# A change to a kernel

A Trainium2 kernel in Tile for eight cores. Each change is traced through the code before it is run; then its result is given, and at the end why.

## The inputs

From the reference program:

~~~python
kernel_name = 'mk_seq_preln_d1_jaxref_r4_6d8ef3'
~~~

The reference program's inputs, by name, type and shape, before any split over the cores:

~~~text
L0_attn_x: bfloat16 [8, 512, 512]
L0_attn_Wq: bfloat16 [512, 512]
L0_attn_Wk: bfloat16 [128, 512]
L0_attn_Wv: bfloat16 [128, 512]
L0_attn_memory: bfloat16 [128, 128]
L0_attn_memory_norm: bfloat16 [128, 1]
L0_attn_memory_weight: bfloat16 [1]
L0_ffn_router_w: bfloat16 [16, 512]
L0_ffn_e_bias: bfloat16 [16]
L0_ffn_gate_up_proj: bfloat16 [16, 384, 512]
L0_ffn_down_proj: bfloat16 [16, 512, 192]
L0_ffn_shared_gate_w: bfloat16 [192, 512]
L0_ffn_shared_up_w: bfloat16 [192, 512]
L0_ffn_shared_down_w: bfloat16 [512, 192]
~~~

## The kernel

This version passes the check below. Lines that stand in the diff are not repeated here, as marked.

~~~python
from concourse import bass, mybir
from concourse.masks import make_identity
BF = mybir.dt.bfloat16
F32 = mybir.dt.float32
U32 = mybir.dt.uint32
# ... lines 6 to 11 stand in the diff
def input_shard_spec():
    ax = ("core_a", "core_b", "hbm")
    return {
        "L0_attn_x": (ax, None, None),
        "L0_ffn_gate_up_proj": (ax, None, None),
        "L0_ffn_down_proj": (ax, None, None),
    }
def kernel(tc, ins, outs):
    nc = tc.nc
    out = outs[0]
# ... lines 22 to 56 stand in the diff
            de = dwn[e].rearrange("(b p) i -> p b i", p=128)
            nc.sync.dma_start(out=Dn[:, e], in_=de[:, :, 0:128])
            nc.sync.dma_start(out=Dt[:, :, 64 * e:64 * e + 64], in_=de[:, :, 128:192])
# ... lines 60 to 101 stand in the diff
        ve = cp.tile([128, NST], F32, name="ve")
# ... lines 103 to 233 stand in the diff
                for i in range(2):
                    q = 2 * hf + i
                    V.scalar_tensor_tensor(out=xa[:, 128 * q:128 * (q + 1)], in0=ps[:, i, 0:128],
# ... lines 237 to 276 stand in the diff
            m2 = wp.tile([128, 2], F32, name="m2")
            V.bn_aggr(out=m2[:], in_=bs[:])
            v2 = wp.tile([128, 1], F32, name="v2")
# ... lines 280 to 300 stand in the diff
            th = wp.tile([128, 16], F32, name="th")
            S.activation(out=th[:], in_=lg[:], func=ACT.Tanh, scale=0.5)
            sc = wp.tile([128, 16], F32, name="sc")
            V.tensor_scalar(out=sc[:], in0=th[:], scalar1=0.5, scalar2=0.5, op0=ALU.mult, op1=ALU.add)
            sel = wp.tile([128, 16], F32, name="sel")
            V.tensor_tensor(out=sel[:], in0=sc[:], in1=eb32[:], op=ALU.add)
            mx = wp.tile([128, 8], F32, name="mx")
            ix = wp.tile([128, 8], U32, name="ix")
            V.max_with_indices(out_max=mx[:], out_indices=ix[:], in_=sel[:])
            ixf = wp.tile([128, 4, 1], F32, name="ixf")
            V.tensor_copy(out=ixf[:, :, 0], in_=ix[:, 0:4])
            eq = wp.tile([128, 4, 16], F32, name="eq")
            V.tensor_tensor(out=eq[:], in0=iota[:], in1=ixf[:].to_broadcast([128, 4, 16]), op=ALU.is_equal)
            mk = wp.tile([128, 16], F32, name="mk")
            V.tensor_reduce(out=mk[:], in_=eq[:].rearrange("p a b -> p b a"), axis=AX.X, op=ALU.add)
            cm = wp.tile([128, 16], F32, name="cm")
            sm = wp.tile([128, 1], F32, name="sm")
            V.scalar_tensor_tensor(out=cm[:], in0=mk[:], scalar=1.0, in1=sc[:], op0=ALU.mult, op1=ALU.mult,
                                   accum_out=sm[:])
# ... lines 320 to 330 stand in the diff
            V.tensor_copy(out=cs[:], in_=cps[0:16, :])
            scr = dp.tile([16, 128], BF, name=f"scr{st}")
            nc.sync.dma_start(out=scr[:, :], in_=cs[:])
            cb = wp.tile([128, 24, 128], BF, name="cb")
            nc.sync.dma_start(out=cb[:, 0:16, :], in_=scr[:, :].partition_broadcast(128))
# ... lines 336 to 347 stand in the diff
            tt_ = wp.tile([128, 2, 128], BF, name="tt", bufs=3)
            S.activation(out=tt_[:], in_=gu[:, :, 0, :], func=ACT.Tanh, scale=0.5)
            B = wp.tile([128, 2, 128], BF, name="B", bufs=3)
            ci = pairs[2 * b][1]
            if ci is None:
                V.tensor_scalar(out=B[:], in0=gu[:, :, 1, :], scalar1=0.5, scalar2=None, op0=ALU.mult)
            else:
                V.tensor_tensor(out=B[:], in0=gu[:, :, 1, :], in1=state[("cb", st)][:, ci:ci + 2, :], op=ALU.mult)
            A = wp.tile([128, 2, 128], BF, name="A", bufs=3)
            V.scalar_tensor_tensor(out=A[:], in0=tt_[:], scalar=1.0, in1=gu[:, :, 0, :], op0=ALU.add, op1=ALU.mult)
            h = wp.tile([128, 2, 128], BF, name="h", bufs=4)
            V.tensor_tensor(out=h[:], in0=A[:], in1=B[:], op=ALU.mult)
            state[("h", st, b)] = h
        def moe_dn(st, b):
            if b == 0:
                state[("y", st)] = pp.tile([128, 512], F32, name="y", tag="y")
            y = state[("y", st)]
            h = state.pop(("h", st, b))
            for i in range(2):
                w = pairs[2 * b + i][0]
# ... lines 368 to 412 stand in the diff
~~~

## The check

Each version is built for the chip and then run in the instruction-level simulator with its race detector on. The run must end, and the outputs must be finite and agree with the reference within bounds. A version can fail by a data race, a semaphore race, a deadlock, NaN or inf, wrong values, a read of memory that it has not written, or a refusal by the build. The simulator fills memory that was never written with NaN and refuses most reads of bytes that still belong to an earlier tile. Tile gives a tile its slot at its first write; tiles of one tag take their slots in the order in which the code first writes them, while other ready work may be reordered; a deadlock over slots is found when the kernel is built.

## Change 1, to the kernel above

~~~diff
--- before.py
+++ after.py
@@ -6,6 +6,7 @@
 ALU = mybir.AluOpType
 ACT = mybir.ActivationFunctionType
 AX = mybir.AxisListType
+ET = mybir.EngineType
 PSUM = bass.MemoryType.PSUM
 NST = 4
 EPS = 1e-5
@@ -22,35 +23,37 @@
     x = ins["L0_attn_x"]
     with (
         tc.tile_pool(name="const", bufs=1) as cp,
+        tc.tile_pool(name="work", bufs=2) as wp,
         tc.tile_pool(name="psum", bufs=1, space=PSUM) as pp,
         tc.tile_pool(name="dram", bufs=1, space=bass.MemoryType.DRAM) as dp,
     ):
-        _body(tc, nc, ins, out, x, cp, pp, dp)
-def _body(tc, nc, ins, out, x, cp, pp, dp):
+        _body(tc, nc, ins, out, x, cp, wp, pp, dp)
+def _body(tc, nc, ins, out, x, cp, wp, pp, dp):
     V, S, G, T = nc.vector, nc.scalar, nc.gpsimd, nc.tensor
     E = [cp.tile([128, 8, 1536], BF, name=f"E{j}") for j in range(3)]
-    outg = [dp.tile([8, 128, 512], BF, name=f"outg{s}") for s in range(NST)]
-    with tc.collective(
-        replica_groups=[list(range(8))],
-        shared_outs=[t[:] for t in E] + [t[:, :, :] for t in outg],
-        sems=3 + NST,
-    ) as cc:
-        startup = tc.tile_pool(name="startup", bufs=1)
-        sp = startup.__enter__()
-        wp = sp
+    outg = [dp.tile([8, 128, 512], BF, name=f"outg{s}") for s in range(NST - 1)]
+    outl = cp.tile([128, 8, 512], BF, name="outl")
+    with (
+        tc.collective(
+            replica_groups=[list(range(8))],
+            shared_outs=[t[:] for t in E] + [t[:, :, :] for t in outg] + [outl[:]],
+            sems=3 + NST,
+        ) as cc,
+        tc.manual_schedule(engines={ET.PE, ET.Activation, ET.DVE}),
+    ):
         xin = cp.tile([128, NST, 512], BF, name="xin")
         for st in range(NST):
             nc.sync.dma_start(out=xin[:, st, :], in_=x[0, st * 128:(st + 1) * 128, :])
-        wq = sp.tile([128, 4, 512], BF, name="wq")
-        nc.scalar.dma_start(out=wq[:], in_=ins["L0_attn_Wq"].rearrange("(q p) h -> p q h", p=128))
-        wkv = sp.tile([128, 2, 512], BF, name="wkv")
+        wkv = cp.tile([128, 2, 512], BF, name="wkv")
         nc.scalar.dma_start(out=wkv[:, 0, :], in_=ins["L0_attn_Wk"][:, :])
         nc.scalar.dma_start(out=wkv[:, 1, :], in_=ins["L0_attn_Wv"][:, :])
+        wq = cp.tile([128, 4, 512], BF, name="wq")
+        nc.scalar.dma_start(out=wq[:], in_=ins["L0_attn_Wq"].rearrange("(q p) h -> p q h", p=128))
         gup = ins["L0_ffn_gate_up_proj"]
         dwn = ins["L0_ffn_down_proj"]
-        GU = sp.tile([128, 6, 512], BF, name="GU")
-        Dn = sp.tile([128, 2, 4, 128], BF, name="Dn")
-        Dt = sp.tile([128, 4, 128], BF, name="Dt")
+        GU = cp.tile([128, 6, 512], BF, name="GU")
+        Dn = cp.tile([128, 2, 4, 128], BF, name="Dn")
+        Dt = cp.tile([128, 4, 128], BF, name="Dt")
         for e in range(2):
             ge = gup[e].rearrange("(a r) h -> r a h", a=2)
             nc.sync.dma_start(out=GU[:, 2 * e:2 * e + 2, :], in_=ge[0:128])
@@ -60,42 +63,65 @@
         for e in range(2):
             ge = gup[e].rearrange("(a r) h -> r a h", a=2)
             nc.sync.dma_start(out=GU[64 * e:64 * e + 64, 4:6, :], in_=ge[128:192])
+        dum = cp.tile([128, 1], F32, name="dum")
+        V.memset(dum[:], 0.0)
+        S.activation(out=dum[:], in_=dum[:], func=ACT.Exp)
+        ident = cp.tile([128, 128], BF, name="ident")
+        make_identity(nc, ident[:])
+        id32 = cp.tile([128, 128], F32, name="id32")
+        G.tensor_copy(out=id32[:], in_=ident[:])
+        mhalf = cp.tile([128, 4], F32, name="mhalf")
+        G.memset(mhalf[:], -0.5)
+        ones = cp.tile([128, 128], BF, name="ones")
+        V.memset(ones[:], 1.0)
+        on32 = cp.tile([128, 128], F32, name="on32")
+        V.memset(on32[:], 1.0)
+        wkT = cp.tile([128, 4, 2, 4, 2, 16], BF, name="wkT")
+        G.memset(wkT[:], 0.0)
+        vA = cp.tile([128, 4, 8, 17], BF, name="vA")
+        G.memset(vA[:, :, :, 16:17], 1.0)
+        mwb = cp.tile([128, 1], BF, name="mwb")
+        nc.scalar.dma_start(out=mwb[:], in_=ins["L0_attn_memory_weight"][:].partition_broadcast(128))
         memN = cp.tile([128, 129], BF, name="memN")
         nc.scalar.dma_start(out=memN[:, 0:128], in_=ins["L0_attn_memory"][:, :])
         nc.scalar.dma_start(out=memN[:, 128:129], in_=ins["L0_attn_memory_norm"][:, :])
-        mwb = cp.tile([128, 1], BF, name="mwb")
-        nc.scalar.dma_start(out=mwb[:], in_=ins["L0_attn_memory_weight"][:].partition_broadcast(128))
-        SG = sp.tile([128, 4, 512], BF, name="SG")
+        SG = cp.tile([128, 4, 512], BF, name="SG")
         G.memset(SG[64:128, 2:4, :], 0.0)
-        SD = sp.tile([128, 4, 256], BF, name="SD")
+        SD = cp.tile([128, 4, 256], BF, name="SD")
         G.memset(SD[:, :, 192:256], 0.0)
         for a, nm in ((0, "L0_ffn_shared_gate_w"), (1, "L0_ffn_shared_up_w")):
             nc.sync.dma_start(out=SG[:, a, :], in_=ins[nm][0:128, :])
             nc.sync.dma_start(out=SG[0:64, 2 + a, :], in_=ins[nm][128:192, :])
         nc.sync.dma_start(out=SD[:, :, 0:192], in_=ins["L0_ffn_shared_down_w"].rearrange("(b p) i -> p b i", p=128))
-        rw = sp.tile([128, 512], BF, name="rw")
+        rw = cp.tile([128, 512], BF, name="rw")
         G.memset(rw[:], 0.0)
-        nc.scalar.dma_start(out=rw[0:16, :], in_=ins["L0_ffn_router_w"][:, :])
+        nc.sync.dma_start(out=rw[0:16, :], in_=ins["L0_ffn_router_w"][:, :])
         ebb = cp.tile([128, 16], BF, name="ebb")
-        nc.scalar.dma_start(out=ebb[:], in_=ins["L0_ffn_e_bias"][:].partition_broadcast(128))
-        ident = cp.tile([128, 128], BF, name="ident")
-        make_identity(nc, ident[:])
-        mhalf = cp.tile([128, 4], F32, name="mhalf")
-        G.memset(mhalf[:], -0.5)
-        half = cp.tile([128, 128], BF, name="half")
-        G.memset(half[:], 0.5)
+        nc.sync.dma_start(out=ebb[:], in_=ins["L0_ffn_e_bias"][:].partition_broadcast(128))
         iota = cp.tile([128, 4, 16], F32, name="iota")
         G.iota(iota[:], pattern=[[0, 4], [1, 16]], base=0, channel_multiplier=0, allow_small_or_imprecise_dtypes=True)
-        eb32 = cp.tile([128, 16], F32, name="eb32")
-        V.tensor_copy(out=eb32[:], in_=ebb[:])
-        wt = cp.tile([128, 1], F32, name="wt")
-        S.activation(out=wt[:], in_=mwb[:], func=ACT.Tanh, scale=0.5)
-        wv = cp.tile([128, 1], F32, name="wv")
-        V.tensor_scalar(out=wv[:], in0=wt[:], scalar1=0.5, scalar2=0.5, op0=ALU.mult, op1=ALU.add)
-        w1m = cp.tile([128, 1], F32, name="w1m")
-        V.tensor_scalar(out=w1m[:], in0=wt[:], scalar1=-0.5, scalar2=0.5, op0=ALU.mult, op1=ALU.add)
+        TAGS = ["gu", "y", "gu", "S", "pv", "S"]
+        tpi = [0]
+        def tp_psum(tags):
+            tpi[0] += 1
+            tag = tags[tpi[0] % len(tags)]
+            return pp.tile([128, 4, 128], BF, name="tp", tag=tag, bufs=1 if tag in ("y", "pv") else 2)
+        def tp4(dst, srcs, eng, tags=TAGS):
+            ps = tp_psum(tags)
+            for i, s_ in enumerate(srcs):
+                T.transpose(ps[:, i, :], s_, ident[:])
+            if dst is None:
+                return ps
+            if eng is V:
+                V.tensor_copy(out=dst, in_=ps[:])
+            else:
+                S.copy(out=dst, in_=ps[:])
+        def blk(t, n=4):
+            return [t[:, 128 * k:128 * (k + 1)] for k in range(n)]
+        xT = cp.tile([128, 4, 512], BF, name="xT")
         mv = cp.tile([128, NST, 2], F32, name="mv")
         for st in range(NST):
+            tp4(xT[:, :, st * 128:(st + 1) * 128], blk(xin[:, st, :]), S)
             bs = wp.tile([128, 6], F32, name="bs")
             V.bn_stats(out=bs[:], in_=xin[:, st, :])
             V.bn_aggr(out=mv[:, st, :], in_=bs[:])
@@ -103,131 +129,99 @@
         V.tensor_scalar(out=ve[:], in0=mv[:, :, 1], scalar1=EPS, scalar2=None, op0=ALU.add)
         rs = cp.tile([128, NST], F32, name="rs")
         G.tensor_tensor(out=rs[:], in0=ve[:], in1=mhalf[:], op=ALU.pow)
-        xn32 = sp.tile([128, NST, 512], F32, name="xn32")
-        xnh = sp.tile([128, NST, 512], BF, name="xnh")
-        xnl = sp.tile([128, NST, 512], BF, name="xnl")
+        psk = tp4(None, blk(wkv[:, 0, :]), None)
+        for e in range(2):
+            V.tensor_copy(out=wkT[:, :, e, :, e, :],
+                          in_=psk[:].rearrange("p k (m e d) -> p k m e d", m=4, e=2)[:, :, :, e, :])
+        wvT = cp.tile([128, 4, 128], BF, name="wvT")
+        tp4(wvT[:], blk(wkv[:, 1, :]), S)
+        Dm = cp.tile([128, NST, 128], BF, name="Dm")
         for st in range(NST):
-            V.tensor_scalar(out=xnh[:, st, :], in0=xin[:, st, :], scalar1=mv[:, st, 0:1], scalar2=rs[:, st:st + 1],
-                            op0=ALU.subtract, op1=ALU.mult)
-        for st in range(NST):
-            V.tensor_scalar(out=xn32[:, st, :], in0=xin[:, st, :], scalar1=mv[:, st, 0:1], scalar2=rs[:, st:st + 1],
-                            op0=ALU.subtract, op1=ALU.mult)
-            G.tensor_tensor(out=xnl[:, st, :], in0=xn32[:, st, :], in1=xnh[:, st, :], op=ALU.subtract)
-        ring = [0]
-        TAGS = ["S", "gu", "S", "gu"]
-        def evac(dst, src):
-            ring[0] += 1
-            if ring[0] % 2:
-                V.tensor_copy(out=dst, in_=src)
-            else:
-                S.copy(out=dst, in_=src)
-        tpi = [0]
-        def tp4(dst, srcs):
-            tpi[0] += 1
-            tag = TAGS[tpi[0] % 4]
-            ps = pp.tile([128, 4, 128], BF, name="tp", tag=tag, bufs=2)
-            for i, s_ in enumerate(srcs):
-                T.transpose(ps[:, i, :], s_, ident[:])
-            evac(dst, ps[:])
-        def blk(t, n=4):
-            return [t[:, 128 * k:128 * (k + 1)] for k in range(n)]
+            V.tensor_scalar(out=Dm[:, st, :], in0=ident[:], scalar1=mv[:, st, 0:1], scalar2=None, op0=ALU.mult)
         wqT = cp.tile([128, 4, 4, 128], BF, name="wqT")
         for q in range(4):
-            tp4(wqT[:, q], blk(wq[:, q, :]))
-        wkT = cp.tile([128, 2, 4, 8, 16], BF, name="wkT")
-        G.memset(wkT[:], 0.0)
-        psk = pp.tile([128, 4, 128], BF, name="tp", tag="S", bufs=2)
-        for k in range(4):
-            T.transpose(psk[:, k, :], wkv[:, 0, 128 * k:128 * (k + 1)], ident[:])
-        pskv = psk[:].rearrange("p k (m e d) -> p k m e d", m=4, e=2)
+            tp4(wqT[:, q], blk(wq[:, q, :]), (S, V)[q % 2])
+        Rd = cp.tile([128, NST, 128], F32, name="Rd")
+        for st in range(NST):
+            V.tensor_scalar(out=Rd[:, st, :], in0=id32[:], scalar1=rs[:, st:st + 1], scalar2=None, op0=ALU.mult)
+        nwk = cp.tile([128, 3, 128], BF, name="nwk")
+        ps = pp.tile([128, 3, 128], F32, name="wsk", tag="gu", bufs=2)
         for e in range(2):
             for k in range(4):
-                dst = wkT[:, e, k].rearrange("p (m e) d -> p m e d", e=2)[:, :, e, :]
-                evac(dst, pskv[:, k, :, e, :])
-        wvT = cp.tile([128, 4, 128], BF, name="wvT")
-        tp4(wvT[:], blk(wkv[:, 1, :]))
-        xTh = cp.tile([128, 4, 512], BF, name="xTh")
-        xTl = cp.tile([128, 4, 512], BF, name="xTl")
-        for st in range(NST):
-            tp4(xTh[:, :, st * 128:(st + 1) * 128], blk(xnh[:, st, :]))
-        kT = cp.tile([128, 2, 512], BF, name="kT")
+                T.matmul(ps[:, e, :], lhsT=ones[:], rhs=wkT[:, k, e].rearrange("p m e d -> p (m e d)"),
+                         start=(k == 0), stop=(k == 3))
+        for k in range(4):
+            T.matmul(ps[:, 2, :], lhsT=ones[:], rhs=wvT[:, k, :], start=(k == 0), stop=(k == 3))
+        S.activation(out=nwk[:], in_=ps[:], func=ACT.Copy, scale=-1.0)
+        nwq = cp.tile([128, 4, 128], BF, name="nwq")
+        ps = pp.tile([128, 4, 128], F32, name="wsq", tag="y")
+        for k in range(4):
+            T.matmul(ps[:], lhsT=ones[:], rhs=wqT[:, :, k, :], start=(k == 0), stop=(k == 3))
+        S.activation(out=nwq[:], in_=ps[:], func=ACT.Copy, scale=-1.0)
+        kps = []
         for e in range(2):
             ps = pp.tile([128, 512], F32, name="prj", tag="S", bufs=2)
             for k in range(4):
-                T.matmul(ps[:], lhsT=wkT[:, e, k].rearrange("p h d -> p (h d)"), rhs=xTh[:, k, :],
-                         start=(k == 0), stop=(k == 3))
-            evac(kT[:, e, :], ps[:])
-        vA = cp.tile([128, 4, 8, 17], BF, name="vA")
-        G.memset(vA[:, :, :, 16:17], 1.0)
-        psv = pp.tile([128, 4, 128], F32, name="prjv", tag="gu", bufs=2)
-        for tt in range(4):
-            for k in range(4):
-                T.matmul(psv[:, tt, :], lhsT=xTh[:, k, tt * 128:(tt + 1) * 128], rhs=wvT[:, k, :],
-                         start=(k == 0), stop=(k == 3))
-        V.tensor_scalar(out=vA[:, :, :, 0:16], in0=psv[:].rearrange("p t (h d) -> p t h d", h=8), scalar1=w1m[:, 0:1],
-                        scalar2=None, op0=ALU.mult)
-        for st in range(NST):
-            tp4(xTl[:, :, st * 128:(st + 1) * 128], blk(xnl[:, st, :]))
-        qT = cp.tile([128, 4, 512], BF, name="qT")
-        sgh = cp.tile([128, 4, 512], BF, name="sgh")
-        sgl = cp.tile([128, 4, 512], BF, name="sgl")
-        for q in range(4):
-            ps = pp.tile([128, 512], F32, name="prj", tag="S" if q % 2 else "gu", bufs=2)
-            for k in range(4):
-                T.matmul(ps[:], lhsT=wqT[:, q, k, :], rhs=xTh[:, k, :], start=(k == 0), stop=False)
-            for k in range(4):
-                T.matmul(ps[:], lhsT=wqT[:, q, k, :], rhs=xTl[:, k, :], start=False, stop=(k == 3))
-            S.copy(out=qT[:, q, :], in_=ps[:])
-            mn = wp.tile([128, 512], F32, name="mn")
-            V.tensor_scalar(out=mn[:], in0=ps[:], scalar1=0.0, scalar2=None, op0=ALU.min)
-            ex = wp.tile([128, 512], F32, name="ex")
+                T.matmul(ps[:], lhsT=wkT[:, k, e].rearrange("p m e d -> p (m e d)"), rhs=xT[:, k, :],
+                         start=(k == 0), stop=False)
+            T.matmul(ps[:], lhsT=nwk[:, e, :], rhs=Dm[:].rearrange("p s t -> p (s t)"), start=False, stop=True)
+            kps.append(ps)
+        rsb = cp.tile([128, 512], F32, name="rsb")
+        ps = pp.tile([128, 512], F32, name="rsp", tag="gu", bufs=2)
+        T.matmul(ps[:], lhsT=on32[:], rhs=Rd[:].rearrange("p s t -> p (s t)"), start=True, stop=True)
+        S.copy(out=rsb[:], in_=ps[:])
+        kT = cp.tile([128, 2, 512], BF, name="kT")
+        for e in range(2):
+            V.tensor_tensor(out=kT[:, e, :], in0=kps[e][:], in1=rsb[:], op=ALU.mult)
+        wt = cp.tile([128, 1], F32, name="wt")
+        S.activation(out=wt[:], in_=mwb[:], func=ACT.Tanh, scale=0.5)
+        wv = cp.tile([128, 1], F32, name="wv")
+        V.tensor_scalar(out=wv[:], in0=wt[:], scalar1=0.5, scalar2=0.5, op0=ALU.mult, op1=ALU.add)
+        w1m = cp.tile([128, 1], F32, name="w1m")
+        V.tensor_scalar(out=w1m[:], in0=wt[:], scalar1=-0.5, scalar2=0.5, op0=ALU.mult, op1=ALU.add)
+        vsc = cp.tile([128, NST], F32, name="vsc")
+        V.tensor_scalar(out=vsc[:], in0=rs[:], scalar1=w1m[:, 0:1], scalar2=None, op0=ALU.mult)
+        state = {}
+        def q_mm(st):
+            ss = slice(st * 128, (st + 1) * 128)
+            ps = pp.tile([128, 4, 128], F32, name="q", tag="gu", bufs=2)
+            for q in range(4):
+                for k in range(4):
+                    T.matmul(ps[:, q, :], lhsT=wqT[:, q, k, :], rhs=xT[:, k, ss], start=(k == 0), stop=False)
+                T.matmul(ps[:, q, :], lhsT=nwq[:, q, :], rhs=Dm[:, st, :], start=False, stop=True)
+            q32 = wp.tile([128, 4, 128], F32, name="q32", bufs=1)
+            V.tensor_tensor(out=q32[:], in0=ps[:], in1=rsb[:, ss].unsqueeze(1).to_broadcast([128, 4, 128]),
+                            op=ALU.mult)
+            qT = wp.tile([128, 4, 128], BF, name="qT")
+            V.tensor_copy(out=qT[:], in_=q32[:])
+            state[("q32", st)] = q32
+            state[("qT", st)] = qT
+        def q_sig(st):
+            q32 = state.pop(("q32", st))
+            mn = wp.tile([128, 4, 128], F32, name="mn", bufs=1)
+            V.tensor_scalar(out=mn[:], in0=q32[:], scalar1=0.0, scalar2=None, op0=ALU.min)
+            ex = wp.tile([128, 4, 128], F32, name="ex", bufs=1)
             S.activation(out=ex[:], in_=mn[:], func=ACT.Exp)
-            sg = wp.tile([128, 512], F32, name="sg")
-            V.scalar_tensor_tensor(out=sg[:], in0=ex[:], scalar=-1.0, in1=ps[:], op0=ALU.add, op1=ALU.max)
-            V.tensor_copy(out=sgh[:, q, :], in_=sg[:])
-            G.tensor_tensor(out=sgl[:, q, :], in0=sg[:], in1=sgh[:, q, :], op=ALU.subtract)
-        einc = []
-        for j in range(3):
-            mine = cp.tile([128, 3, 4, 128], BF, name=f"mine{j}")
-            for a in range(2):
-                tp4(mine[:, a], blk(GU[:, 2 * j + a, :]))
-            if j < 2:
-                srcs = [Dn[:, j, b, :] for b in range(4)]
-            else:
-                srcs = [Dt[:, b, :] for b in range(4)]
-            tp4(mine[:, 2], srcs)
-            einc.append(cc.remote_dma_broadcast_einops(
-                E[j][:], mine[:].rearrange("p a b c -> p (a b c)"), remote_sem=cc.sems[j], repeat="R p f -> S p R f"))
-        shw = []
-        for j in range(2):
-            t = cp.tile([128, 3, 4, 128], BF, name=f"shw{j}")
-            for a in range(2):
-                tp4(t[:, a], blk(SG[:, 2 * j + a, :]))
-            tp4(t[:, 2], [SD[:, b, 128 * j:128 * (j + 1)] for b in range(4)])
-            shw.append(t[:].rearrange("p a b c -> p (a b c)"))
-        rT = cp.tile([128, 4, 128], BF, name="rT")
-        tp4(rT[:], blk(rw[:]))
-        for j in range(3):
-            cc.wait_inc(cc.sems[j], einc[j], acquire=[E[j][:]])
-        startup.__exit__(None, None, None)
-        work = tc.tile_pool(name="work", bufs=2)
-        wp = work.__enter__()
-        pairs = [(shw[0], None), (shw[1], None)]
-        for j in range(3):
-            for R in range(8):
-                pairs.append((E[j][:, R, :], j * 8 + R))
-        NB = len(pairs) // 2
-        state = {}
+            state[("ex", st)] = (ex, q32)
+        def q_sig2(st):
+            ex, q32 = state.pop(("ex", st))
+            sg = wp.tile([128, 4, 128], F32, name="sg", bufs=1)
+            V.scalar_tensor_tensor(out=sg[:], in0=ex[:], scalar=-1.0, in1=q32[:], op0=ALU.add, op1=ALU.max)
+            sgh = wp.tile([128, 4, 128], BF, name="sgh", bufs=1)
+            V.tensor_copy(out=sgh[:], in_=sg[:])
+            sgl = wp.tile([128, 4, 128], BF, name="sgl", bufs=1)
+            G.tensor_tensor(out=sgl[:], in0=sg[:], in1=sgh[:], op=ALU.subtract)
+            state[("sg", st)] = (sgh, sgl)
         def xa_stage(st):
-            ss = slice(st * 128, (st + 1) * 128)
+            sgh, sgl = state.pop(("sg", st))
             xa = wp.tile([128, 512], F32, name="xa")
             rd = wp.tile([128, 4], F32, name="rd")
             for hf in range(2):
                 ps = pp.tile([128, 2, 129], F32, name="nd", tag="gu", bufs=2)
                 for i in range(2):
                     q = 2 * hf + i
-                    T.matmul(ps[:, i, :], lhsT=sgh[:, q, ss], rhs=memN[:], start=True, stop=False)
-                    T.matmul(ps[:, i, :], lhsT=sgl[:, q, ss], rhs=memN[:], start=False, stop=True)
+                    T.matmul(ps[:, i, :], lhsT=sgh[:, q, :], rhs=memN[:], start=True, stop=False)
+                    T.matmul(ps[:, i, :], lhsT=sgl[:, q, :], rhs=memN[:], start=False, stop=True)
                 V.reciprocal(out=rd[:, 2 * hf:2 * hf + 2], in_=ps[:, :, 128])
                 V.tensor_scalar(out=rd[:, 2 * hf:2 * hf + 2], in0=rd[:, 2 * hf:2 * hf + 2], scalar1=wv[:, 0:1],
                                 scalar2=None, op0=ALU.mult)
@@ -237,40 +231,46 @@
                                            scalar=rd[:, q:q + 1], in1=xin[:, st, 128 * q:128 * (q + 1)],
                                            op0=ALU.mult, op1=ALU.add)
             state[("xa", st)] = xa
-            state[("x2", st)] = wp.tile([128, 512], F32, name="x2", bufs=3)
-        def qk_stage(st, q, e):
-            ss = slice(st * 128, (st + 1) * 128)
+        def qk(st, i):
+            q, e = i // 2, i % 2
+            qT = state[("qT", st)]
             sp = [pp.tile([128, 2, 512], F32, name="S", tag="S", bufs=2) for _ in range(2)]
-            for tt in range(4):
-                for m in range(4):
-                    rows = slice(32 * m, 32 * m + 32)
-                    T.matmul(sp[m // 2][:, m % 2, tt * 128:(tt + 1) * 128], lhsT=kT[rows, e, tt * 128:(tt + 1) * 128],
-                             rhs=qT[rows, q, ss], start=True, stop=True, tile_position=(32 * m, 0))
-            Ps = []
-            for i in range(2):
-                P = wp.tile([128, 2, 512], BF, name="P", bufs=4)
-                S.activation(out=P[:], in_=sp[i][:], func=ACT.Exp, scale=0.25)
-                Ps.append(P)
-            state[("P", st, q, e)] = Ps
-        def pv_stage(st, q, e):
-            Ps = state.pop(("P", st, q, e))
+            if st == 0:
+                order = [(m, tt) for h in range(2) for tt in range(4) for m in (2 * h, 2 * h + 1)]
+            else:
+                order = [(m, tt) for tt in range(4) for m in range(4)]
+            for m, tt in order:
+                rows = slice(32 * m, 32 * m + 32)
+                T.matmul(sp[m // 2][:, m % 2, tt * 128:(tt + 1) * 128], lhsT=kT[rows, e, tt * 128:(tt + 1) * 128],
+                         rhs=qT[rows, q, :], start=True, stop=True, tile_position=(32 * m, 0))
+            state[("S", st, i)] = sp
+            state[("P", st, i)] = []
+        def ex(st, i, half):
+            P = wp.tile([128, 2, 512], BF, name="P", bufs=4)
+            S.activation(out=P[:], in_=state[("S", st, i)][half][:], func=ACT.Exp, scale=0.25)
+            state[("P", st, i)].append(P)
+        def pv(st, i):
+            q, e = i // 2, i % 2
+            Ps = state.pop(("P", st, i))
+            if i == 0:
+                state[("x2", st)] = wp.tile([128, 512], F32, name="x2", bufs=3)
             if e == 0:
                 state["pv"] = pp.tile([128, 8, 17], F32, name="pv", tag="pv")
-            pv = state["pv"]
+            pvt = state["pv"]
             for m in range(4):
                 h = 2 * m + e
                 for tt in range(4):
-                    T.matmul(pv[:, h, :], lhsT=Ps[m // 2][:, m % 2, tt * 128:(tt + 1) * 128], rhs=vA[:, tt, h, :],
+                    T.matmul(pvt[:, h, :], lhsT=Ps[m // 2][:, m % 2, tt * 128:(tt + 1) * 128], rhs=vA[:, tt, h, :],
                              start=(tt == 0), stop=(tt == 3))
             if e == 1:
                 rc = wp.tile([128, 8, 1], F32, name="rc")
-                V.reciprocal(out=rc[:], in_=pv[:, :, 16:17])
+                V.reciprocal(out=rc[:], in_=pvt[:, :, 16:17])
                 at = wp.tile([128, 8, 16], F32, name="at")
-                V.tensor_tensor(out=at[:], in0=pv[:, :, 0:16], in1=rc[:].to_broadcast([128, 8, 16]), op=ALU.mult)
+                V.tensor_tensor(out=at[:], in0=pvt[:, :, 0:16], in1=rc[:].to_broadcast([128, 8, 16]), op=ALU.mult)
                 fs = slice(128 * q, 128 * (q + 1))
                 V.tensor_tensor(out=state[("x2", st)][:, fs], in0=at[:].rearrange("p h d -> p (h d)"),
                                 in1=state[("xa", st)][:, fs], op=ALU.add)
-        def post_stage(st):
+        def post_a(st):
             x2 = state[("x2", st)]
             bs = wp.tile([128, 6], F32, name="bs")
             V.bn_stats(out=bs[:], in_=x2[:])
@@ -280,21 +280,30 @@
             V.tensor_scalar(out=v2[:], in0=m2[:, 1:2], scalar1=EPS, scalar2=None, op0=ALU.add)
             r2 = wp.tile([128, 1], F32, name="r2")
             G.tensor_tensor(out=r2[:], in0=v2[:], in1=mhalf[:, 0:1], op=ALU.pow)
-            n32 = wp.tile([128, 512], F32, name="n32")
+            state[("ln2", st)] = (m2, r2)
+        def post_b(st):
+            x2 = state[("x2", st)]
+            m2, r2 = state.pop(("ln2", st))
+            nh = wp.tile([128, 512], BF, name="nh", bufs=1)
+            V.tensor_scalar(out=nh[:], in0=x2[:], scalar1=m2[:, 0:1], scalar2=r2[:, 0:1], op0=ALU.subtract,
+                            op1=ALU.mult)
+            n32 = wp.tile([128, 512], F32, name="n32", bufs=1)
             V.tensor_scalar(out=n32[:], in0=x2[:], scalar1=m2[:, 0:1], scalar2=r2[:, 0:1], op0=ALU.subtract,
                             op1=ALU.mult)
-            nh = wp.tile([128, 512], BF, name="nh")
-            V.tensor_copy(out=nh[:], in_=n32[:])
-            nl = wp.tile([128, 512], BF, name="nl")
-            V.tensor_tensor(out=nl[:], in0=n32[:], in1=nh[:], op=ALU.subtract)
+            nl = wp.tile([128, 512], BF, name="nl", bufs=1)
+            G.tensor_tensor(out=nl[:], in0=n32[:], in1=nh[:], op=ALU.subtract)
+            state[("n", st)] = (nh, nl)
+        def post_c(st):
+            nh, nl = state.pop(("n", st))
             ps = pp.tile([128, 8, 128], BF, name="x2tp", tag="gu", bufs=2)
             for i, src in enumerate((nh, nl)):
                 for k in range(4):
                     T.transpose(ps[:, 4 * i + k, :], src[:, 128 * k:128 * (k + 1)], ident[:])
             x2T = wp.tile([128, 8, 128], BF, name="x2T")
-            S.copy(out=x2T[:, 0:4], in_=ps[:, 0:4])
-            V.tensor_copy(out=x2T[:, 4:8], in_=ps[:, 4:8])
+            V.tensor_copy(out=x2T[:], in_=ps[:])
             state[("x2T", st)] = x2T
+        def post_d(st):
+            x2T = state[("x2T", st)]
             lg = pp.tile([128, 16], F32, name="lg", tag="pv")
             for i in range(8):
                 T.matmul(lg[:], lhsT=x2T[:, i, :], rhs=rT[:, i % 4, 0:16], start=(i == 0), stop=(i == 7))
@@ -320,11 +329,12 @@
             V.tensor_scalar(out=sm[:], in0=sm[:], scalar1=1e-20, scalar2=None, op0=ALU.add)
             rr = wp.tile([128, 1], F32, name="rr")
             V.reciprocal(out=rr[:], in_=sm[:])
-            cw = wp.tile([128, 128], BF, name="cw")
-            G.memset(cw[:], 0.0)
+            cw = cws[st % 2]
             V.tensor_scalar(out=cw[:, 0:16].rearrange("p (j r) -> p r j", j=2),
                             in0=cm[:].rearrange("p (r j) -> p r j", j=2), scalar1=rr[:, 0:1], scalar2=0.5,
                             op0=ALU.mult, op1=ALU.mult)
+        def post_e(st):
+            cw = cws[st % 2]
             cps = pp.tile([128, 128], BF, name="ctp", tag="pv")
             T.transpose(cps[:], cw[:], ident[:])
             cs = wp.tile([16, 128], BF, name="cs")
@@ -336,12 +346,18 @@
             nc.sync.dma_start(out=cb[0:64, 16:24, :], in_=scr[0:8, :].partition_broadcast(64))
             nc.sync.dma_start(out=cb[64:128, 16:24, :], in_=scr[8:16, :].partition_broadcast(64))
             state[("cb", st)] = cb
+        shw = [cp.tile([128, 3, 4, 128], BF, name=f"shw{j}") for j in range(2)]
+        pairs = [(shw[j][:].rearrange("p a b c -> p (a b c)"), None) for j in range(2)]
+        for j in range(3):
+            for R in range(8):
+                pairs.append((E[j][:, R, :], j * 8 + R))
+        NB = len(pairs) // 2
         def moe_gu(st, b):
             x2T = state[("x2T", st)]
             gu = pp.tile([128, 2, 2, 128], F32, name="gu", tag="gu", bufs=2)
-            for i in range(2):
-                w = pairs[2 * b + i][0]
-                for a in range(2):
+            for a in range(2):
+                for i in range(2):
+                    w = pairs[2 * b + i][0]
                     for k in range(4):
                         T.matmul(gu[:, i, a, :], lhsT=w[:, a * 512 + k * 128:a * 512 + (k + 1) * 128],
                                  rhs=x2T[:, k, :], start=(k == 0), stop=(k == 3))
@@ -368,45 +384,150 @@
                 T.matmul(y[:], lhsT=h[:, i, :], rhs=w[:, 1024:1536], start=(b == 0 and i == 0),
                          stop=(b == NB - 1 and i == 1))
             if b == NB - 1:
-                o = wp.tile([128, 512], BF, name="o")
+                o = wp.tile([128, 512], BF, name="o", bufs=1)
                 V.tensor_tensor(out=o[:], in0=y[:], in1=state[("x2", st)][:], op=ALU.add)
-                inc = cc.remote_dma_broadcast_einops(outg[st][:, :, :], o[:], remote_sem=cc.sems[3 + st],
-                                                     repeat="R p f -> S R p f")
-                cc.wait_inc(cc.sems[3 + st], inc, acquire=[outg[st][:, :, :]])
-                nc.sync.dma_start(out=out[:, st * 128:(st + 1) * 128, :], in_=outg[st][:, :, :])
-        def attn_steps(st):
-            yield lambda: xa_stage(st)
-            bl = [(q, e) for q in range(4) for e in range(2)]
-            for i in range(len(bl) + 1):
-                def step(i=i):
-                    if i < len(bl):
-                        qk_stage(st, *bl[i])
-                    if i > 0:
-                        pv_stage(st, *bl[i - 1])
-                yield step
-            yield lambda: post_stage(st)
-        def moe_steps(st):
-            D = 2
-            for b in range(NB + D):
-                def step(b=b):
-                    if b < NB:
-                        moe_gu(st, b)
-                    if b >= D:
-                        moe_dn(st, b - D)
-                yield step
-        for f in attn_steps(0):
-            f()
-        for st in range(NST):
-            mo = list(moe_steps(st))
-            at = list(attn_steps(st + 1)) if st + 1 < NST else []
-            na, nm = len(at), len(mo)
-            ia = 0
-            for i, f in enumerate(mo):
-                while ia < na and ia * nm <= i * na:
-                    at[ia]()
-                    ia += 1
+                rows = slice(st * 128, (st + 1) * 128)
+                if st < NST - 1:
+                    og = outg[st][:, :, :]
+                    inc = cc.remote_dma_broadcast_einops(og, o[:], remote_sem=cc.sems[3 + st],
+                                                         repeat="R p f -> S R p f")
+                    cc.wait_inc(cc.sems[3 + st], inc, acquire=[og])
+                    nc.sync.dma_start(out=out[:, rows, :], in_=og)
+                else:
+                    inc = cc.remote_dma_broadcast_einops(outl[:], o[:], remote_sem=cc.sems[3 + st],
+                                                         repeat="R p f -> S p R f")
+                    cc.wait_inc(cc.sems[3 + st], inc, acquire=[outl[:]])
+                    nc.sync.dma_start(out=out[:, rows, :].rearrange("r p f -> p r f"), in_=outl[:])
+        q_mm(0)
+        psv = pp.tile([128, 4, 128], F32, name="prjv", tag="y")
+        for tt in range(4):
+            for k in range(4):
+                T.matmul(psv[:, tt, :], lhsT=xT[:, k, tt * 128:(tt + 1) * 128], rhs=wvT[:, k, :],
+                         start=(k == 0), stop=False)
+            T.matmul(psv[:, tt, :], lhsT=Dm[:, tt, :], rhs=nwk[:, 2, :], start=False, stop=True)
+        qk(0, 0)
+        ex(0, 0, 0)
+        ex(0, 0, 1)
+        for tt in range(4):
+            V.tensor_scalar(out=vA[:, tt, :, 0:16], in0=psv[:, tt, :].rearrange("p (h d) -> p h d", h=8),
+                            scalar1=vsc[:, tt:tt + 1], scalar2=None, op0=ALU.mult)
+        einc = [None] * 3
+        minet = [None] * 3
+        FT = ["gu", "y", "gu"]
+        def exp_w(j, a):
+            if minet[j] is None:
+                minet[j] = cp.tile([128, 3, 4, 128], BF, name=f"mine{j}")
+            mine = minet[j]
+            if a < 2:
+                srcs = blk(GU[:, 2 * j + a, :])
+            elif j < 2:
+                srcs = [Dn[:, j, b, :] for b in range(4)]
+            else:
+                srcs = [Dt[:, b, :] for b in range(4)]
+            tp4(mine[:, a], srcs, V, FT)
+            if a == 2:
+                einc[j] = cc.remote_dma_broadcast_einops(
+                    E[j][:], mine[:].rearrange("p a b c -> p (a b c)"), remote_sem=cc.sems[j],
+                    repeat="R p f -> S p R f")
+                cc.wait_inc(cc.sems[j], einc[j], acquire=[E[j][:]])
+        def shr_w(j, a):
+            if a < 2:
+                tp4(shw[j][:, a], blk(SG[:, 2 * j + a, :]), V, FT)
+            else:
+                tp4(shw[j][:, 2], [SD[:, b, 128 * j:128 * (j + 1)] for b in range(4)], V, FT)
+        rT = cp.tile([128, 4, 128], BF, name="rT")
+        fill = [lambda j=j, a=a: exp_w(j, a) for j in range(3) for a in range(3)]
+        fill.insert(0, lambda: q_sig(0))
+        fill.insert(2, lambda: q_sig2(0))
+        fill.insert(4, lambda: xa_stage(0))
+        fill += [lambda j=j, a=a: shr_w(j, a) for j in range(2) for a in range(3)]
+        fill += [lambda: tp4(rT[:], blk(rw[:]), V, FT)]
+        fill += [lambda: q_mm(1), lambda: q_sig(1), lambda: q_sig2(1)]
+        nf = len(fill)
+        done = 0
+        for i in range(1, 9):
+            if i < 8:
+                qk(0, i)
+                ex(0, i, 0)
+                ex(0, i, 1)
+            lim = (i * nf) // 8
+            while done < lim:
+                fill[done]()
+                done += 1
+            pv(0, i - 1)
+        eb32 = cp.tile([128, 16], F32, name="eb32")
+        V.tensor_copy(out=eb32[:], in_=ebb[:])
+        cws = [cp.tile([128, 128], BF, name=f"cw{i}") for i in range(2)]
+        for t in cws:
+            G.memset(t[:], 0.0)
+        def pieces(st):
+            L = []
+            for i in range(9):
+                L.append((i if i < 8 else None, i - 1 if i else None, st))
+            return L
+        att = []
+        for st in range(1, NST):
+            for i in range(8):
+                att.append((st, i))
+        posts = []
+        stream = []
+        for n, (st, i) in enumerate(att):
+            pre = [lambda st=st, i=i: qk(st, i)]
+            mid0 = [lambda st=st, i=i: ex(st, i, 0)]
+            mid1 = [lambda st=st, i=i: ex(st, i, 1)]
+            tail = []
+            if n > 0:
+                ps_, pi = att[n - 1]
+                tail.append(lambda a=ps_, b=pi: pv(a, b))
+            stream.append([pre, mid0, mid1, tail])
+        def hook(n, f):
+            stream[n][3].append(f)
+        hook(0, lambda: post_a(0))
+        hook(0, lambda: xa_stage(1))
+        hook(1, lambda: post_b(0))
+        hook(2, lambda: post_c(0))
+        hook(2, lambda: post_d(0))
+        hook(3, lambda: post_e(0))
+        for st in (1, 2):
+            base = 8 * (st - 1)
+            hook(base + 4, lambda st=st: q_mm(st + 1))
+            hook(base + 5, lambda st=st: q_sig(st + 1))
+            hook(base + 6, lambda st=st: q_sig2(st + 1))
+            hook(base + 7, lambda st=st: xa_stage(st + 1))
+            hook(base + 8, lambda st=st: post_a(st))
+            hook(base + 9, lambda st=st: post_b(st))
+            hook(base + 10, lambda st=st: post_c(st))
+            hook(base + 11, lambda st=st: post_d(st))
+            hook(base + 12, lambda st=st: post_e(st))
+        fin = [lambda: pv(3, 7), lambda: post_a(3), lambda: post_b(3), lambda: post_c(3), lambda: post_d(3),
+               lambda: post_e(3)]
+        for f in fin:
+            stream.append([[], [], [], [f]])
+        moes = [(st, b) for st in range(NST) for b in range(NB)]
+        D = 2
+        LEAD = 5
+        si = 0
+        def run(item, g=None):
+            pre, m0, m1, tail = item if item else ([], [], [], [])
+            for f in pre + m0:
                 f()
-            while ia < na:
-                at[ia]()
-                ia += 1
-        work.__exit__(None, None, None)
+            if g is not None and g < len(moes):
+                moe_gu(*moes[g])
+            for f in m1 + tail:
+                f()
+            if g is not None and g >= D and g - D < len(moes):
+                moe_dn(*moes[g - D])
+        while si < LEAD:
+            run(stream[si])
+            si += 1
+        rate = 8 / 11
+        acc = 0.0
+        for g in range(len(moes) + D):
+            acc += rate
+            item = None
+            if acc >= 1 and si < len(stream):
+                item = stream[si]
+                si += 1
+                acc -= 1
+            run(item, g)
+        assert si == len(stream)
~~~

### Trace

1. The diff in order.
- Pools: `wp` opens beside `cp`; the `startup` pool goes and its tiles move to `cp`. `outl` [128,8,512] BF is new.
- `tc.manual_schedule(engines={ET.PE, ET.Activation, ET.DVE})` is new.
- Loads are reordered; `ones`, `on32`, `id32` and `wkT` (new layout) are added.
- `tp4` rotates over tags gu, y, S and pv.
- LayerNorm 1 is folded into the projections through `Dm`, `Rd`, `nwk`, `nwq` and `rsb`.
- `q_mm`, `q_sig`, `q_sig2`, `xa_stage`, `qk`, `ex` and `pv` replace the older stages; some `wp` tags go to bufs=1.
- `post_stage` is split into `post_a` to `post_e`; `lg` and `ctp` use tag pv, and `cw` becomes two constant tiles.
- `moe_gu` swaps two loops; the last output goes through `outl`.
- The driver becomes a fill list, a stream with hooks, and `run`.

2. SBUF bytes per partition, since much moved to `cp`. E is 73728, `outl` 8192, `xin` 4096, wkv/wq/GU/Dn/Dt 15360, SG/SD/rw 7168, mine and shw 15360. The remaining `cp` tiles bring the sum to about 148.8 thousand. The `wp` tiles give about 60.9 thousand: cb 12288, P 8192, x2 6144, xa 4096, x2T 4096, the q32 chain 10240, the expert tiles 6656, and others. Small tiles padded to 32 bytes add about 1.8 thousand. The total is near 211500 against about 208 KiB usable, by the Trainium skill's SBUF page. It fits, narrowly.

3. PSUM banks. S is [128,2,512] F32, 4 KiB, two slots: 4 banks. gu has a 2 KiB maximum and two slots: 2 banks. y is 1 and pv is 1. The total is 8, so the memory is full and pv has exactly one slot: `pp` has bufs=1, and the `tp` tile passes `bufs=1 if tag in ("y", "pv")`.

4. Is the folded arithmetic right? `nwk` is minus the column sum, equal on every partition, since `ones` is the stationary operand. `lhsT=nwk[:, e, :], rhs=Dm` gives minus colsum[c] times mean[t], because `Dm` is diagonal. `on32` against `Rd` spreads rs[t] to all partitions. `kT` multiplies by `rsb`; for v, t is the partition and `vsc[:, tt]` scales it. The three groups of `wsk` share a bank but run start to stop in sequence, so no open group is cleared. This agrees with the old result.

5. `wkT` writes: `wkT[:, :, e, :, e, :]` takes 128×4×4×16 from `psk`, and `G.memset(wkT[:], 0.0)` covers the other half. Head 2m+e lands at m*2+e, as `qk` expects. `kT` and `q32` each take one PSUM input and one SBUF input. These operands are legal.

6. Startup rotation of tags: calls 1 to 4 take y, gu, S, pv; `psk` S; `wvT` gu; `wqT` y, gu, S, pv. Each is evacuated right after its transposes, except `psk`, which is read before the second next S tile. The two `kps` tiles hold both S slots until `kT`, and `rsp` uses gu, so nothing there needs S. In the fill, FT uses gu and y; `prjv` is read before the fill starts, and the MoE `y` begins after it. This part runs through.

7. `P` has 4 slots: `ex(n)` takes two while `pv(n-1)` holds two. `q32`, `sg` and `sgh` have one slot each; `q_mm(1)` is placed after `q_sig2(0)` and `xa_stage(0)` in the fill. These drain in order.

8. Tag pv in the stream. `pv` allocates `state["pv"]` when `e == 0` and both writes it again and reads it when `e == 1` (`V.reciprocal(out=rc[:], in_=pvt[:, :, 16:17])`). Between those calls the single slot is occupied. Does anything else ask for pv in between? `post_d` makes `lg` and `post_e` makes `cps`, both with tag pv.

9. Hand run of the hooks. Stream item n holds `pv(*att[n-1])` in its tail, then the hooks.
- n=0: no pv; `post_a(0)`, `xa_stage(1)`.
- n=1: pv(1,0), e=0, opens the tile; `post_b(0)` takes no PSUM.
- n=2: pv(1,1), e=1, closes the tile and reads it; then `post_c(0)`, `post_d(0)` with `lg`. The slot comes free, so this is fine.
- n=3: pv(1,2), e=0, opens a new tile; then `post_e(0)` issues `T.transpose(cps[:], cw[:], ident[:])` into tag pv.
- n=4: pv(1,3), e=1, would close the tile of n=3.

10. At n=3, `cps` makes its first write while the tile of pv(1,2) is live. That tile is released only after all its accessors, which include the matmuls and vector reads of pv(1,3). Those are later in the code. Could PE run pv(1,3) first? Before the change the scheduler could have moved ready matmuls ahead. Now PE, ACT and DVE are named in `manual_schedule`, read here as keeping the written order, so the transpose stands in front of the pv(1,3) matmuls. The transpose waits for the slot, and the slot waits for matmuls behind the transpose. This is a cycle, and it lies in the first five items (`LEAD = 5`), before any MoE work.

11. Is it a single slip? With base 0, `post_d(1)` sits at n=11, after pv(2,2), e=0: `lg` hits the same cycle. `post_e(1)` at n=12 follows e=1 and would be fine. `post_d(2)` at n=19, after pv(3,2), repeats it. In the passing code `post_stage` followed the whole attention of a tile, and no manual order was set.

12. The rest, briefly. `post_e(st)` precedes the MoE reads of `cb`: item 12 is taken before g=13, item 20 before g=26. The last items are used up by g=39. `x2`, `x2T` and `cb` slots free in time, and `outl` is acquired before its store. No fault is visible there.

13. Weighing. The space total is close but fits. The pv slot cycle holds on every schedule that keeps PE in written order, and it would be found during the build, before any run. The remaining doubt is whether manual order is that strict. The forecast is a deadlock over the single pv slot.

Verdict before the run: it deadlocks (chance of passing: 9 in 100).

### Result

The version deadlocked.

~~~text
concourse.bass_interp.DeadlockException: Deadlock detected!
Tile ctp_1098 (needed by I-1099, InstMatmult from kernel.py::339) is waiting for a slot of tag 'pv' of pool 'psum' (bufs=1); all of that tag's slots are held by pv_1081.
If the tiles on a line above must be live at the same time, raise bufs= for their tag or give some of them another tag.
Core 0, ins I-1101, InstTensorCopy from kernel.py::341 deadlocked waiting for instruction I-1099, InstMatmult from kernel.py::339 to complete in instruction I-1101
Core 0, ins I-1103, InstDMACopy from kernel.py::343 deadlocked waiting for instruction I-1101, InstTensorCopy from kernel.py::341 to complete in instruction I-1103
Core 0, ins I-1105, InstDMACopy from kernel.py::345 deadlocked waiting for instruction I-1103, InstDMACopy from kernel.py::343 to complete in instruction I-1105
Core 0, ins I-1106, InstDMACopy from kernel.py::346 deadlocked waiting for instruction I-1103, InstDMACopy from kernel.py::343 to complete in instruction I-1106
Core 0, ins I-1107, InstDMACopy from kernel.py::347 deadlocked waiting for instruction I-1103, InstDMACopy from kernel.py::343 to complete in instruction I-1107
Core 0, ins I-1110, InstMatmult from kernel.py::244 deadlocked waiting for instruction I-1099, InstMatmult from kernel.py::339 to start in instruction I-1110
Core 0, ins I-1111, InstMatmult from kernel.py::244 deadlocked waiting for instruction I-1110, InstMatmult from kernel.py::244 to start in instruction I-1111
Core 0, ins I-1112, InstMatmult from kernel.py::244 deadlocked waiting for instruction I-1110, InstMatmult from kernel.py::244 to start in instruction I-1112
Core 0, ins I-1113, InstMatmult from kernel.py::244 deadlocked waiting for instruction I-1110, InstMatmult 
~~~

## Trying a fix

Steps 8 to 11 found this fault: ctp_1098 is `cps` of `post_e(0)`, its transpose I-1099 waits for the one pv slot held by pv_1081, and I-1110 stands behind it. Both this hook and the `post_d` hook at `base + 11` must move to even items.

~~~diff
--- before.py
+++ after.py
@@ -488,5 +488,5 @@
         hook(2, lambda: post_c(0))
         hook(2, lambda: post_d(0))
-        hook(3, lambda: post_e(0))
+        hook(4, lambda: post_e(0))
         for st in (1, 2):
             base = 8 * (st - 1)
@@ -498,5 +498,5 @@
             hook(base + 9, lambda st=st: post_b(st))
             hook(base + 10, lambda st=st: post_c(st))
-            hook(base + 11, lambda st=st: post_d(st))
+            hook(base + 10, lambda st=st: post_d(st))
             hook(base + 12, lambda st=st: post_e(st))
         fin = [lambda: pv(3, 7), lambda: post_a(3), lambda: post_b(3), lambda: post_c(3), lambda: post_d(3),
~~~

Even items end with the e=1 call, so the pv slot is free for `lg` at items 2, 10 and 18 and for `ctp` at 4, 12 and 20. Item 4 still lies inside `LEAD = 5`, before the first read of `cb`. No tile or byte is added. The risk left is a hidden fault elsewhere in the large change, such as a wrong value or another manual-order cycle; the counts of the other tags show none. Chance of passing: 83 in 100.

The patched version passed the check.

The run confirms that the two moved hooks together clear the deadlock and that the outputs agree; the patched version was not run on a chip. The patch cures the fault for the check and keeps the manual order. `post_e(0)` now comes one item later and `post_d(1)` and `post_d(2)` one item earlier. Neither hunk was tested alone. Moving `lg` and `cps` to an existing tag such as gu is another place to mend. A new tag would find no free bank, by the count in step 3.

## Why change 1 failed

A slot returns only after the last use of its tile, and `tc.manual_schedule(engines={ET.PE, ...})` keeps PE in written order. A first write that waits for a slot must therefore not stand, in an order that is kept, ahead of an instruction that must run before that slot returns. Here the transpose into `cps` stands on PE ahead of the matmuls of pv(1,3), which still write the held tile. The rule comes from the code and the message. Before the change no manual order was set, and `post_stage` came after the last `pv_stage` of its tile, so no half-finished pair stood open.

On a chip. The build stops while the instructions are being ordered, so no program exists and nothing reaches a chip.

The trace in hindsight. The forecast was right, and by the real cause. Steps 8 to 10 decided it. The result settles the doubt in steps 10 and 13 about how strictly `manual_schedule` keeps order.

Step 11's two `lg` cycles, at n=11 and n=19, do not appear in the printed part of the message, so they rest on the reading of the code. The patched version has neither, since `post_d` now follows an e=1 call at n=10 and n=18. Step 2's total is a rounded estimate; the patch leaves the SBUF tiles unchanged and the version passed, so the space fits.

To carry over. When a change fixes an engine's order and interleaves stages, list for each tag every tile's first write and later uses in that order. Wherever a first write finds all the tag's slots held, check that no instruction needed to free one of them stands behind it. With one slot, any second tile first written between two uses of the first on that engine fails this check.
